# A change to a kernel

A Trainium2 kernel in Tile. Each change is traced through the code before it is run; then its result is given, and at the end why.

## The inputs

From the reference program:

~~~python
kernel_name = 'mk_sandwich_d1_jaxref_r4_2899e7'
_drawn_inputs = setup_inputs
def setup_inputs(seed: int=0):
    np.random.seed(seed)
    _w = jnp.asarray
    def _L0_attn_setup():
        import jax, jax.numpy as jnp
        import numpy as np
        B, S, DIM, HD = (64, 200, 256, 128)
        BASE = 10000.0
        def _rope(t, cos, sin):
            tr = t[..., 0::2]
            ti = t[..., 1::2]
            rr = tr * cos - ti * sin
            ri = tr * sin + ti * cos
            return jnp.stack([rr, ri], axis=-1).reshape(t.shape)
        key = jax.random.key(seed)
        ks = jax.random.split(key, 5)
        x = jax.random.normal(ks[0], (B, S, DIM), jnp.float32)
        si = DIM ** (-0.5)
        so = HD ** (-0.5)
        wq = jax.random.normal(ks[1], (HD, DIM), jnp.float32) * si
        wk = jax.random.normal(ks[2], (HD, DIM), jnp.float32) * si
        wv = jax.random.normal(ks[3], (HD, DIM), jnp.float32) * si
        wo = jax.random.normal(ks[4], (DIM, HD), jnp.float32) * so
        return {'x': x, 'wq': wq, 'wk': wk, 'wv': wv, 'wo': wo}
    _L0_attn_in = _L0_attn_setup()
    def _L0_ffn_setup():
        import jax, jax.numpy as jnp
        import numpy as np
        EPS = 1e-09
        RMS_EPS = 1e-06
        TOP_K = 2
        LOOPS = 2
        def _rmsnorm(x, w):
            var = jnp.mean(x * x, axis=-1, keepdims=True)
            return x * jax.lax.rsqrt(var + RMS_EPS) * w
        def _swiglu(x, w1, w3, w2):
            h = jax.nn.silu(x @ w1) * (x @ w3)
            return h @ w2
        key = jax.random.key(seed)
        ks = jax.random.split(key, 5)
        B, S, D, F, E = (4, 512, 256, 512, 8)
        z = jax.random.normal(ks[0], (B, S, D), dtype=jnp.float32)
        norm_w = jnp.ones((D,), dtype=jnp.float32)
        router_w = jax.random.normal(ks[1], (D, E), dtype=jnp.float32) * 0.02
        w1 = jax.random.normal(ks[2], (E, D, F), dtype=jnp.float32) * 0.02
        w3 = jax.random.normal(ks[3], (E, D, F), dtype=jnp.float32) * 0.02
        w2 = jax.random.normal(ks[4], (E, F, D), dtype=jnp.float32) * 0.02
        return {'z': z, 'norm_w': norm_w, 'router_w': router_w, 'w1': w1, 'w3': w3, 'w2': w2}
    _L0_ffn_in = _L0_ffn_setup()
    _d = {'L0_attn_x': _L0_attn_in['x'], 'L0_attn_wq': _L0_attn_in['wq'], 'L0_attn_wk': _L0_attn_in['wk'], 'L0_attn_wv': _L0_attn_in['wv'], 'L0_attn_wo': _L0_attn_in['wo'], 'L0_ffn_norm_w': _L0_ffn_in['norm_w'], 'L0_ffn_router_w': _L0_ffn_in['router_w'], 'L0_ffn_w1': _L0_ffn_in['w1'], 'L0_ffn_w3': _L0_ffn_in['w3'], 'L0_ffn_w2': _L0_ffn_in['w2']}
    _x0 = _d['L0_attn_x']
    _d['L0_attn_x'] = jax.random.normal(jax.random.fold_in(jax.random.key(seed), 1), (2, 2048, 256), dtype=_x0.dtype)
    del _x0
    return _d
def setup_inputs(seed=0):
    import zlib
    import numpy as np
    out = dict(_drawn_inputs(seed))
    spreads = {'L0_ffn_norm_w': (1.0, 0.6)}
    factors = {'L0_ffn_router_w': 4.253, 'L0_ffn_w1': 3.705, 'L0_ffn_w3': 3.655, 'L0_ffn_w2': 3.656}
    for name, (base, spread) in spreads.items():
        noise = np.random.default_rng([zlib.crc32(name.encode()), seed]).standard_normal(out[name].shape)
        drawn = base * np.exp(spread * noise) if base else spread * noise
        out[name] = jnp.asarray(drawn.astype(out[name].dtype))
    for name, factor in factors.items():
        out[name] = (out[name] * factor).astype(out[name].dtype)
    return out
~~~

## The kernel

This version passes the check below. Lines that stand in the diff are not repeated here, as marked.

~~~python
import math
from contextlib import ExitStack
import concourse.bass as bass
import concourse.tile as tile
from concourse import mybir
from concourse._compat import with_exitstack
from concourse.masks import make_identity
F32 = mybir.dt.float32
I32 = mybir.dt.int32
AF = mybir.ActivationFunctionType
ALU = mybir.AluOpType
AX = mybir.AxisListType
PSUM = bass.MemoryType.PSUM
DRAM = bass.MemoryType.DRAM
P = 128
G = 4
LN_EPS = 1e-5
RMS_EPS = 1e-6
TOPK_EPS = 1e-9
LOOPS = 2
TOP_K = 2
@with_exitstack
def attn_moe_kernel(
    ctx: ExitStack,
    tc: tile.TileContext,
    x: bass.AP,
    wq: bass.AP,
    wk: bass.AP,
    wv: bass.AP,
    wo: bass.AP,
    norm_w: bass.AP,
    router_w: bass.AP,
    w1: bass.AP,
    w3: bass.AP,
    w2: bass.AP,
    cos: bass.AP,
    sin: bass.AP,
    out: bass.AP,
):
    nc = tc.nc
    B, S, D = x.shape
    HD = wq.shape[0]
    E, _, F = w1.shape
    ND = D // P
    NF = F // P
    TB = G * P
    NT = S // P
    NBS = S // TB
    NB = B * NBS
# ... lines 50 to 55 stand in the diff
    left = dict(side="left")
    right = dict(side="right")
    const = ctx.enter_context(tc.tile_pool(name="const", bufs=1, **left))
    wpool = ctx.enter_context(tc.tile_pool(name="experts", bufs=1, **left))
    small = ctx.enter_context(tc.tile_pool(name="small", bufs=4, **left))
    dram = ctx.enter_context(tc.tile_pool(name="scratch", bufs=1, space=DRAM))
    big = ctx.enter_context(tc.tile_pool(name="big", bufs=2, **right))
    x1d = [
# ... lines 64 to 87 stand in the diff
        nc.vector.memset(order[:, e, :], float(E - e))
    ones = const.tile([P, P], F32, name="ones")
    nc.vector.memset(ones, 1.0)
    before = const.tile([P, P], F32, name="before")
    nc.gpsimd.affine_select(
        out=before,
        in_=ones,
        pattern=[[1, P]],
        compare_op=ALU.is_gt,
        fill=0.0,
        base=0,
        channel_multiplier=-1,
    )
# ... lines 101 to 112 stand in the diff
    def rsqrt(dst, src, eps):
        n = dst.shape[1]
# ... lines 115 to 124 stand in the diff
        rsqrt(rstd[:, :n], mv[:, :n, 1], LN_EPS)
        return mv, rstd
    def ln_apply(dst, src, mv, rstd, t):
        nc.vector.tensor_scalar(
            dst, src, mv[:, t, 0:1], rstd[:, t : t + 1], ALU.subtract, ALU.mult
        )
    def load_expert(e):
        a = ND * F
        nc.sync.dma_start(
            out=wall[:, e, :a].rearrange("p (c f) -> p c f", c=ND),
            in_=w1[e].rearrange("(c p) f -> p c f", p=P),
        )
        nc.sync.dma_start(
            out=wall[:, e, a : 2 * a].rearrange("p (c f) -> p c f", c=ND),
            in_=w3[e].rearrange("(c p) f -> p c f", p=P),
        )
        nc.sync.dma_start(
            out=wall[:, e, 2 * a :].rearrange("p (c d) -> p c d", c=NF),
            in_=w2[e].rearrange("(c p) d -> p c d", p=P),
        )
    class Turn:
# ... lines 146 to 168 stand in the diff
                        in1=router[0][:, e, :],
                        op0=ALU.mult,
                        op1=ALU.add,
                        scale=1.0,
# ... lines 173 to 182 stand in the diff
            oh = rpool.tile([P, E, NT], F32, tag=f"{tag}_oh", name=f"{tag}_oh")
            km = rpool.tile([P, 1, NT], F32, tag="km", name="km")
            nc.vector.tensor_reduce(m[:, 0, :], s.rearrange("p e t -> p t e"), AX.X, ALU.max)
            nc.vector.tensor_tensor(oh, s, m.to_broadcast(full), ALU.is_equal)
            nc.vector.tensor_mul(oh, oh, order)
            nc.vector.tensor_reduce(km[:, 0, :], oh.rearrange("p e t -> p t e"), AX.X, ALU.max)
            nc.vector.tensor_tensor(oh, oh, km.to_broadcast(full), ALU.is_equal)
            return m, oh
        def route(self, pool, tag):
            full = [P, E, NT]
            by_t = "p e t -> p t e"
            s = rpool.tile(full, F32, tag="sco", name="sco")
            m = rpool.tile([P, 1, NT], F32, tag="lgm", name="lgm")
            nc.vector.tensor_reduce(m[:, 0, :], self.lg.rearrange(by_t), AX.X, ALU.max)
            nc.vector.tensor_tensor(s, self.lg, m.to_broadcast(full), ALU.subtract)
            nc.scalar.activation(s, s, AF.Exp)
            nc.vector.tensor_reduce(m[:, 0, :], s.rearrange(by_t), AX.X, ALU.add)
            nc.vector.reciprocal(m, m)
            nc.vector.tensor_tensor(s, s, m.to_broadcast(full), ALU.mult)
            m1, oh1 = self.first_of_largest(s, "t1")
            s2 = rpool.tile(full, F32, tag="sco2", name="sco2")
            nc.vector.scalar_tensor_tensor(s2, oh1, -2.0, s, ALU.mult, ALU.add)
            m2, oh2 = self.first_of_largest(s2, "t2")
            den = rpool.tile([P, 1, NT], F32, tag="den", name="den")
# ... lines 207 to 226 stand in the diff
            nc.vector.tensor_tensor(
                posf, cum.rearrange("p e t -> p (e t)"), pc[:, 1, :], ALU.subtract
            )
            first = rpool.tile([P, E], F32, tag="first", name="first")
            num = rpool.tile([P, E, 1], F32, tag="num", name="num")
# ... lines 232 to 244 stand in the diff
            nc.vector.scalar_tensor_tensor(
                off[:, :, 0], off[:, :, 0], float(P), first, ALU.mult, ALU.subtract
            )
            nc.vector.tensor_tensor(pos, pos, off.to_broadcast(full), ALU.add)
            nc.vector.tensor_tensor(posf, posf, pc[:, 0, :], ALU.add)
            self.rows = []
            for k, oh in enumerate((oh1, oh2)):
                nc.vector.tensor_mul(oh, oh, pos)
                pf = rpool.tile([P, NT], F32, tag="pf", name="pf")
                nc.vector.tensor_reduce(pf, oh.rearrange(by_t), AX.X, ALU.add)
# ... lines 255 to 297 stand in the diff
                ln_apply(z[:, t, :], z[:, t, :], mv, rstd, t)
# ... lines 299 to 305 stand in the diff
    with tc.tile_pool(name="proj1", bufs=1, **right) as p1, tc.tile_pool(
        name="proj", bufs=2, **right
# ... lines 308 to 315 stand in the diff
            nc.scalar.dma_start(out=t, in_=w)
            wn.append(t)
        won = p1.tile([P, ND, HD], F32, name="won")
# ... lines 319 to 325 stand in the diff
        cs = p1.tile([P, NT, HD // 2], F32, name="cs")
        sn = p1.tile([P, NT, HD // 2], F32, name="sn")
        nc.scalar.dma_start(out=cs, in_=cos)
        nc.scalar.dma_start(out=sn, in_=sin)
        load_x(1)
        nc.scalar.dma_start(
            out=nw, in_=norm_w.rearrange("(o d) -> o d", o=1).to_broadcast([P, D])
# ... lines 333 to 356 stand in the diff
            hT = pp.tile([P, ND, TB], F32, tag="hT", name="hT")
            for c in range(ND):
                tp = ps_t.tile([P, G, P], F32, tag="tp", name="tp_h")
                for t in range(G):
                    nc.tensor.transpose(tp[:, t, :], h[:, t, c * P : (c + 1) * P], ident)
                nc.scalar.copy(hT[:, c, :].rearrange("p (t s) -> p t s", t=G), tp)
# ... lines 363 to 369 stand in the diff
                        lhsT=hT[:, c, t * P : (t + 1) * P],
                        rhs=wqkvT[:, c, :],
                        start=(c == 0),
                        stop=(c == ND - 1),
                    )
                nc.scalar.copy(vn[b][:, ti, :], pm[:, 2 * HD :])
                tc_ = pp.tile([P, 2, HD // 2, 2], F32, tag="rc", name="rc")
                ts_ = pp.tile([P, 2, HD // 2, 2], F32, tag="rs", name="rs")
                src = pm[:, : 2 * HD].rearrange("p (j f i) -> p j f i", j=2, i=2)
                shape = [P, 2, HD // 2, 2]
                nc.vector.tensor_tensor(
                    tc_, src, cs[:, ti, None, :, None].to_broadcast(shape), ALU.mult
                )
                nc.vector.tensor_tensor(
                    ts_, src, sn[:, ti, None, :, None].to_broadcast(shape), ALU.mult
                )
                dst = qk[:, t].rearrange("p j (f i) -> p j f i", i=2)
                nc.gpsimd.tensor_tensor(
                    dst[:, :, :, 0], tc_[:, :, :, 0], ts_[:, :, :, 1], ALU.subtract
                )
                nc.gpsimd.tensor_tensor(
                    dst[:, :, :, 1], tc_[:, :, :, 1], ts_[:, :, :, 0], ALU.add
                )
            return qk
        def transpose_qk(n, qk):
            b, g = divmod(n, NBS)
            for j in range(2):
                tp = ps_t.tile([P, G, P], F32, tag="tp", name="tp_qk")
                for t in range(G):
                    nc.tensor.transpose(tp[:, t, :], qk[:, t, j, :], ident)
                nc.any.tensor_copy(
                    qkT[b][:, j, g * TB : (g + 1) * TB].rearrange("p (t s) -> p t s", t=G), tp
                )
        waiting = None
        for n in range(NB):
            qk = project(n)
            if waiting is not None:
                transpose_qk(*waiting)
            waiting = (n, qk)
        transpose_qk(*waiting)
        tp = ps_t.tile([P, D], F32, tag="tp", name="tp_rw")
# ... lines 411 to 421 stand in the diff
    def spread_router(pool, tag):
        rwb = p_v.tile([P, E, D], F32, tag="v", name="rwb")
        for e in range(0, E, 2):
            tp = pool.tile([P, 2, D], F32, tag=tag, name="tp_rb")
            for j in range(2):
                pick = ident[:E, e + j : e + j + 1].to_broadcast([E, P])
                nc.tensor.matmul(tp[:, j, :], lhsT=pick, rhs=rwT, start=True, stop=True)
            nc.vector.tensor_copy(rwb[:, e : e + 2, :], tp)
        return rwb
    KC = 512
# ... lines 432 to 438 stand in the diff
        name="att_o", bufs=1, space=PSUM
    ) as ps_o:
        def scores(b, qi):
            m4 = small.tile([P, NKC], F32, tag="m4", name="m4")
            chunks = []
            for c in range(NKC):
                sc = ps_s.tile([P, KC], F32, tag="sc", name="sc")
                nc.tensor.matmul(
                    sc,
                    lhsT=qkT[b][:, 0, qi * P : (qi + 1) * P],
                    rhs=qkT[b][:, 1, c * KC : (c + 1) * KC],
                    start=True,
                    stop=True,
                )
                nc.vector.tensor_reduce(m4[:, c : c + 1], sc, AX.X, ALU.max)
                chunks.append(sc)
            nm = small.tile([P, 1], F32, tag="nm", name="nm")
            nc.vector.tensor_reduce(nm, m4, AX.X, ALU.max)
            nc.vector.tensor_scalar_mul(nm, nm, -SCALE)
            pr = []
            s4 = small.tile([P, NKC], F32, tag="s4", name="s4")
            for c in range(NKC):
                pc = pprob.tile([P, KC], F32, tag="pr", name="pr")
                nc.scalar.activation(
                    pc, chunks[c], AF.Exp, bias=nm, scale=SCALE, accum_out=s4[:, c : c + 1]
                )
                pr.append(pc)
            rs = small.tile([P, 1], F32, tag="rsum", name="rsum", bufs=8)
            nc.vector.tensor_reduce(rs, s4, AX.X, ALU.add)
            nc.vector.reciprocal(rs, rs)
            return pr, rs
        def values(b, prs, po, k0, k1):
            for kk in range(k0, k1, 2):
                tp = ps_t.tile([P, 2, QG, P], F32, tag="tp", name="tp_p")
                for j in range(2):
                    c, k = divmod((kk + j) * P, KC)
                    for i, (pr, _) in enumerate(prs):
# ... lines 476 to 515 stand in the diff
        for i in range(0, len(tiles), QG):
            b, q0 = tiles[i]
            prs, ready = ready, []
            po = ps_o.tile([P, QG * P], F32, tag="po", name="po")
            for j in range(QG):
                if i + QG + j < len(tiles):
                    ready.append(scores(*tiles[i + QG + j]))
                values(b, prs, po, j * NT // QG, (j + 1) * NT // QG)
            attention_out(b, q0, prs, po)
# ... lines 525 to 553 stand in the diff
            for c in range(ND):
# ... lines 555 to 560 stand in the diff
            )
            p1 = ps_h.tile([P, F], F32, tag="p1", name="p1")
            p3 = ps_h.tile([P, F], F32, tag="p3", name="p3")
            for j, ps in enumerate((p1, p3)):
                for c in range(ND):
                    o = j * A + c * F
                    nc.tensor.matmul(
                        ps,
                        lhsT=self.xT[:, c, :],
                        rhs=wall[:, bass.ds(self.e, 1), o : o + F].rearrange("p o f -> p (o f)"),
                        start=(c == 0),
                        stop=(c == ND - 1),
                    )
            a = fp.tile([P, F], F32, tag="a", name="a")
            nc.scalar.activation(a, p1, AF.Silu)
            self.g = fp.tile([P, F], F32, tag="g", name="g")
            nc.vector.tensor_tensor(self.g, a, p3, ALU.mult)
        def turn_hidden(self):
            tp = ps_g.tile([P, NF, P], F32, tag="tg", name="tg")
            for f in range(NF):
                nc.tensor.transpose(tp[:, f, :], self.g[:, f * P : (f + 1) * P], ident)
            self.gT = fp.tile([P, NF, P], F32, tag="gT", name="gT")
            nc.vector.tensor_copy(self.gT, tp)
        def mix(self):
            py = ps_x.tile([P, D], F32, tag="y", name="py")
            for f in range(NF):
                o = 2 * A + f * D
                nc.tensor.matmul(
                    py,
                    lhsT=self.gT[:, f, :],
                    rhs=wall[:, bass.ds(self.e, 1), o : o + D].rearrange("p o d -> p (o d)"),
                    start=(f == 0),
# ... lines 593 to 626 stand in the diff
    jobs[0].turned()
    for m in range(n + 2):
        if m + 3 < n:
            jobs[m + 3].load()
        if m < n:
            jobs[m].hidden()
        if 0 <= m - 1 < n:
            jobs[m - 1].turn_hidden()
        if m + 1 < n:
            jobs[m + 1].turned()
        if m - 2 >= 0:
            jobs[m - 2].mix()
        if m < n:
# ... lines 640 to 646 stand in the diff
        np.arange(0, hd, 2, dtype=np.float32) / np.float32(hd)
    )
    ang = np.zeros((seq, hd // 2), np.float32)
    ang[1:] = np.arange(seq - 1, dtype=np.float32)[:, None] * inv_freq[None, :]
    def by_tile(a):
        return np.ascontiguousarray(a.reshape(seq // P, P, hd // 2).transpose(1, 0, 2))
    return by_tile(np.cos(ang)), by_tile(np.sin(ang))
_INS = [
    "L0_attn_x",
    "L0_attn_wq",
    "L0_attn_wk",
    "L0_attn_wv",
    "L0_attn_wo",
    "L0_ffn_norm_w",
    "L0_ffn_router_w",
    "L0_ffn_w1",
    "L0_ffn_w3",
    "L0_ffn_w2",
]
def kernel(**inputs):
    import numpy as np
    import concourse.bacc as bacc
    from concourse.bass_utils import run_bass_kernel_spmd
    nc = bacc.Bacc("TRN2", target_bir_lowering=False, num_devices=1)
    arrays = {f"in_{name}": np.ascontiguousarray(inputs[name]) for name in _INS}
    _, seq, _ = inputs["L0_attn_x"].shape
    arrays["rope_cos"], arrays["rope_sin"] = _rope_tables(seq, inputs["L0_attn_wq"].shape[0])
    args = [
        nc.dram_tensor(name, a.shape, mybir.dt.from_np(a.dtype), kind="ExternalInput").ap()
        for name, a in arrays.items()
    ]
    args.append(
        nc.dram_tensor("out_0", inputs["L0_attn_x"].shape, F32, kind="ExternalOutput").ap()
    )
    with tile.TileContext(nc) as tc:
        attn_moe_kernel(tc, *args)
    r = run_bass_kernel_spmd(nc, [arrays], core_ids=[0])
    return r.results[0]["out_0"]
~~~

## The check

Each version is built for the chip and then run in the instruction-level simulator with its race detector on. The run must end, and the outputs must be finite and agree with the reference within bounds. A version can fail by a data race, a semaphore race, a deadlock, NaN or inf, wrong values, a read of memory that it has not written, or a refusal by the build. The simulator fills memory that was never written with NaN and refuses most reads of bytes that still belong to an earlier tile. Tile gives a tile its slot at its first write; tiles of one tag take their slots in the order in which the code first writes them, while other ready work may be reordered; a deadlock over slots is found when the kernel is built.

## Change 1, to the kernel above

~~~diff
--- before.py
+++ after.py
@@ -50,6 +50,8 @@
     SCALE = 1.0 / math.sqrt(HD)
     NX = TOP_K * NT + E - 1
     WE = 2 * ND * F + NF * D
+    R = D + E + 4
+    C_W, C_ID = D, D + E
     xb = x.rearrange("b s d -> (b s) d").rearrange("(n t p) d -> n p t d", t=G, p=P)
     x2 = x.rearrange("b s d -> (b s) d").rearrange("(n t p) d -> n p t d", t=2, p=P)
     ob = out.rearrange("b s d -> (b s) d").rearrange("(n t p) d -> n p t d", t=2, p=P)
@@ -64,24 +66,16 @@
         [dram.tile([P, 2, D], F32, name=f"x1d{b}_{i}", tag=f"x1d{b}_{i}") for i in range(NT // 2)]
         for b in range(B)
     ]
-    zd = [
-        [
-            [
-                dram.tile([P, 2, D], F32, name=f"zd{b}_{l}_{i}", tag=f"zd{b}_{l}_{i}")
-                for i in range(NT // 2)
-            ]
-            for l in range(LOOPS)
-        ]
-        for b in range(B)
-    ]
-    xs_d = [dram.tile([NX * P, D], F32, name=f"xs{b}", tag=f"xs{b}") for b in range(B)]
-    ys_d = [
-        [dram.tile([NX * P, D], F32, name=f"ys{b}_{l}", tag=f"ys{b}_{l}") for l in range(LOOPS)]
+    zd = [dram.tile([S + P, D], F32, name=f"zd{b}", tag=f"zd{b}") for b in range(B)]
+    def zrows(b, i):
+        return zd[b][2 * i * P : 2 * (i + 1) * P, :].rearrange("(t p) d -> p t d", p=P)
+    xs_d = [
+        [dram.tile([NX * P, R], F32, name=f"xs{b}_{l}", tag=f"xs{b}_{l}") for l in range(LOOPS)]
         for b in range(B)
     ]
     ident = const.tile([P, P], F32, name="ident")
     make_identity(nc, ident)
-    neg_half = const.tile([P, G], F32, name="neg_half")
+    neg_half = const.tile([P, NT], F32, name="neg_half")
     nc.vector.memset(neg_half, -0.5)
     order = const.tile([P, E, NT], F32, name="order")
     for e in range(E):
@@ -101,12 +95,17 @@
     steps = const.tile([P, E, NT], F32, name="steps")
     for t in range(NT):
         nc.vector.memset(steps[:, :, t], float(t * P))
-    tiles_i = const.tile([P, NX, E - 1], F32, name="tiles_i")
+    tiles_i = const.tile([P, NX, E], F32, name="tiles_i")
     for i in range(NX):
         nc.vector.memset(tiles_i[:, i, :], float(i))
-    one_row = const.tile([P, E * NT], F32, name="one_row")
-    nc.vector.memset(one_row, 1.0)
+    token = const.tile([P, NT], I32, name="token")
+    nc.gpsimd.iota(token, pattern=[[P, NT]], base=0, channel_multiplier=1)
     nw = const.tile([P, D], F32, name="nw")
+    csum = const.tile([P, E], F32, name="csum")
+    woT = const.tile([P, D + E], F32, name="woT")
+    mvs = [const.tile([P, 3, NT, 2], F32, name=f"mvs{b}") for b in range(B)]
+    rds = [const.tile([P, 3, NT], F32, name=f"rds{b}") for b in range(B)]
+    yw = [const.tile([P, NT, E], F32, name=f"yw{b}") for b in range(B)]
     rwT = const.tile([E, D], F32, name="rwT")
     p_v = ctx.enter_context(tc.tile_pool(name="values", bufs=2, **left))
     wall = wpool.tile([P, E, WE], F32, name="wall")
@@ -115,10 +114,15 @@
         v = small.tile([P, G], F32, tag="rs_v", name="rs_v")
         nc.vector.tensor_scalar_add(v[:, :n], src, eps)
         nc.gpsimd.tensor_tensor(dst, v[:, :n], neg_half[:, :n], ALU.pow)
-    def ln_stats(src, n):
+    def ln_stats(src, n, kept=None):
         st = small.tile([P, G, 6], F32, tag="ln_st", name="ln_st")
-        mv = small.tile([P, G, 2], F32, tag="ln_mv", name="ln_mv")
-        rstd = small.tile([P, G], F32, tag="ln_rstd", name="ln_rstd")
+        if kept is None:
+            mv = small.tile([P, G, 2], F32, tag="ln_mv", name="ln_mv")
+            rstd = small.tile([P, G], F32, tag="ln_rstd", name="ln_rstd")
+        else:
+            b, k, t0 = kept
+            mv = mvs[b][:, k, t0 : t0 + n, :]
+            rstd = rds[b][:, k, t0 : t0 + n]
         for t in range(n):
             nc.vector.bn_stats(st[:, t, :], src[:, t, :])
             nc.vector.bn_aggr(mv[:, t, :], st[:, t, :])
@@ -146,23 +150,69 @@
         def __init__(self, b, loop):
             self.b, self.loop = b, loop
         def start(self):
-            self.zn = big.tile([P, NT, D], F32, tag="big", name="zn")
+            self.zn = big.tile([P, NT, R], F32, tag="big", name="zn")
             self.lg = rpool.tile([P, E, NT], F32, tag="lg", name="lg", bufs=2)
-        def normed(self, z, i):
+            nc.vector.tensor_copy(self.zn[:, :, C_ID].bitcast(I32), token)
+        def load(self, i):
+            z = rpool.tile([P, 2, D], F32, tag="z", name="z", bufs=2)
+            nc.sync.dma_start(out=z, in_=zrows(self.b, i))
+            return z
+        def first_logits(self):
+            full = [P, NT, E]
+            def col(a):
+                return a.rearrange("p (t o) -> p t o", o=1).to_broadcast(full)
+            mx, my, m1 = (mvs[self.b][:, k, :, 0] for k in range(3))
+            rx, ry, r1 = (rds[self.b][:, k, :] for k in range(3))
+            sd = rpool.tile([P, NT], F32, tag="fl_sd", name="fl_sd")
+            sh = rpool.tile([P, NT], F32, tag="fl_sh", name="fl_sh")
+            self.rms = rpool.tile([P, NT], F32, tag="fl_rms", name="fl_rms")
+            acc = rpool.tile(full, F32, tag="cum", name="fl_acc")
+            tmp = rpool.tile(full, F32, tag="pos", name="fl_tmp")
+            ms = rpool.tile([P, NT], F32, tag="fl_ms", name="fl_ms")
+            nc.vector.tensor_mul(ms, mvs[self.b][:, 2, :, 1], r1)
+            nc.vector.tensor_mul(ms, ms, r1)
+            nc.vector.tensor_scalar_add(ms, ms, RMS_EPS)
+            nc.gpsimd.tensor_tensor(self.rms, ms, neg_half, ALU.pow)
+            nc.vector.scalar_tensor_tensor(
+                sd, mvs[self.b][:, 0, :, 1], LN_EPS, rx, ALU.add, ALU.mult
+            )
+            nc.vector.tensor_mul(sh, my, ry)
+            nc.vector.tensor_tensor(sh, mx, sh, ALU.subtract)
+            nc.vector.tensor_tensor(sh, sh, m1, ALU.subtract)
+            nc.vector.tensor_tensor(acc, vn[self.b][:, :, HD:], col(sd), ALU.mult)
+            nc.vector.tensor_tensor(tmp, yw[self.b], col(ry), ALU.mult)
+            nc.vector.tensor_add(acc, acc, tmp)
+            nc.vector.tensor_tensor(
+                tmp, csum.rearrange("p (o e) -> p o e", o=1).to_broadcast(full), col(sh), ALU.mult
+            )
+            nc.vector.tensor_add(acc, acc, tmp)
+            nc.vector.tensor_mul(sd, r1, self.rms)
+            nc.vector.tensor_tensor(self.lg.rearrange("p e t -> p t e"), acc, col(sd), ALU.mult)
+        def first_norm(self, z, i):
+            for t in range(2):
+                nc.vector.scalar_tensor_tensor(
+                    self.zn[:, 2 * i + t, :D],
+                    z[:, t, :],
+                    self.rms[:, 2 * i + t : 2 * i + t + 1],
+                    nw,
+                    ALU.mult,
+                    ALU.mult,
+                )
+        def norm(self, z, i):
             ss = small.tile([P, 2], F32, tag="ss", name="ss")
-            sq = rpool.tile([P, D], F32, tag="sq", name="sq")
+            sq = rpool.tile([P, D], F32, tag="junk", name="sq")
             for t in range(2):
                 nc.scalar.activation(sq, z[:, t, :], AF.Square, accum_out=ss[:, t : t + 1])
             nc.vector.tensor_scalar_mul(ss, ss, 1.0 / D)
             rstd = small.tile([P, 2], F32, tag="rms", name="rms")
             rsqrt(rstd, ss, RMS_EPS)
             for t in range(2):
-                zn = self.zn[:, 2 * i + t, :]
+                zn = self.zn[:, 2 * i + t, :D]
                 nc.vector.scalar_tensor_tensor(
                     zn, z[:, t, :], rstd[:, t : t + 1], nw, ALU.mult, ALU.mult
                 )
                 for e in range(E):
-                    pd = rpool.tile([P, D], F32, tag="pd", name="pd")
+                    pd = rpool.tile([P, D], F32, tag="junk", name="pd")
                     nc.vector.tensor_tensor_reduce(
                         out=pd,
                         in0=zn,
@@ -173,10 +223,6 @@
                         scalar=0.0,
                         accum_out=self.lg[:, e, 2 * i + t : 2 * i + t + 1],
                     )
-        def norm(self, i):
-            z = rpool.tile([P, 2, D], F32, tag="z", name="z", bufs=2)
-            nc.sync.dma_start(out=z, in_=zd[self.b][self.loop][i])
-            self.normed(z, i)
         def first_of_largest(self, s, tag):
             full = [P, E, NT]
             m = rpool.tile([P, 1, NT], F32, tag=f"{tag}_m", name=f"{tag}_m")
@@ -207,20 +253,20 @@
             nc.vector.tensor_add(den, m1, m2)
             nc.vector.tensor_scalar_add(den, den, TOPK_EPS)
             nc.vector.reciprocal(den, den)
-            self.wt = [
-                rpool.tile([P, NT], F32, tag=f"wt{k}", name=f"wt{k}", bufs=2) for k in range(2)
-            ]
-            nc.vector.tensor_mul(self.wt[0], m1[:, 0, :], den[:, 0, :])
-            nc.vector.tensor_mul(self.wt[1], m2[:, 0, :], den[:, 0, :])
             ch = rpool.tile(full, F32, tag="ch", name="ch")
             nc.vector.tensor_add(ch, oh1, oh2)
+            cw = self.zn[:, :, C_W : C_W + E]
+            nc.vector.tensor_tensor(s, s, ch, ALU.mult)
+            nc.vector.tensor_tensor(
+                cw, s.rearrange(by_t), den.rearrange("p o t -> p t o").to_broadcast([P, NT, E]), ALU.mult
+            )
             chf = ch.rearrange("p e t -> p (e t)")
             pc = pool.tile([P, 2, E * NT], F32, tag=tag, name="pc")
             nc.tensor.matmul(pc[:, 0, :], lhsT=before, rhs=chf, start=True, stop=True)
             nc.tensor.matmul(pc[:, 1, :], lhsT=ones, rhs=chf, start=True, stop=True)
             cum = rpool.tile(full, F32, tag="cum", name="cum")
             nc.vector.tensor_tensor_scan(
-                cum.rearrange("p e t -> p (e t)"), one_row, pc[:, 1, :], 0.0, ALU.mult, ALU.add
+                cum.rearrange("p e t -> p (e t)"), ones[:, : E * NT], pc[:, 1, :], 0.0, ALU.mult, ALU.add
             )
             pos = rpool.tile(full, F32, tag="pos", name="pos")
             posf = pos.rearrange("p e t -> p (e t)")
@@ -232,13 +278,13 @@
             nc.vector.memset(first[:, 0:1], 0.0)
             nc.vector.tensor_copy(first[:, 1:], cum[:, : E - 1, NT - 1])
             nc.vector.tensor_tensor(num[:, :, 0], cum[:, :, NT - 1], first, ALU.subtract)
-            more = rpool.tile(full, F32, tag="more", name="more")
+            more = rpool.tile(full, F32, tag="sco2", name="more")
             nc.vector.tensor_tensor(more, num.to_broadcast(full), steps, ALU.is_gt)
             nt = rpool.tile([P, E], F32, tag="nt", name="nt")
             nc.vector.tensor_reduce(nt, more, AX.X, ALU.add)
             end = rpool.tile([P, 1, E], F32, tag="end", name="end")
             nc.vector.tensor_tensor_scan(
-                end[:, 0, :], one_row[:, :E], nt, 0.0, ALU.mult, ALU.add
+                end[:, 0, :], ones[:, :E], nt, 0.0, ALU.mult, ALU.add
             )
             off = rpool.tile([P, E, 1], F32, tag="off", name="off")
             nc.vector.tensor_tensor(off[:, :, 0], end[:, 0, :], nt, ALU.subtract)
@@ -255,43 +301,30 @@
                 pi = rpool.tile([P, NT], I32, tag=f"row{k}", name=f"row{k}", bufs=2)
                 nc.vector.tensor_copy(pi, pf)
                 self.rows.append(pi)
-            past = rpool.tile([P, NX, E - 1], F32, tag="past", name="past")
+            past = rpool.tile([P, NX, E + 1], F32, tag="past", name="past")
+            nc.vector.memset(past[:, :, 0:1], 1.0)
             nc.vector.tensor_tensor(
-                past, tiles_i, end[:, :, : E - 1].to_broadcast([P, NX, E - 1]), ALU.is_ge
-            )
+                past[:, :, 1:], tiles_i, end.to_broadcast([P, NX, E]), ALU.is_ge
+            )
+            self.of = rpool.tile([P, NX, E], F32, tag="of", name="of", bufs=2)
+            nc.vector.tensor_tensor(self.of, past[:, :, :E], past[:, :, 1:], ALU.subtract)
             ef = rpool.tile([P, NX], F32, tag="ef", name="ef")
-            nc.vector.tensor_reduce(ef, past, AX.X, ALU.add)
+            nc.vector.tensor_reduce(ef, past[:, :, 1:E], AX.X, ALU.add)
             self.expert = rpool.tile([P, NX], I32, tag="expert", name="expert", bufs=2)
             nc.vector.tensor_copy(self.expert, ef)
         def scatter(self, t):
+            group = f"rows{self.b}_{self.loop}"
             for k in range(2):
-                nc.gpsimd.indirect_dma_start(
-                    out=xs_d[self.b],
+                i = nc.gpsimd.indirect_dma_start(
+                    out=xs_d[self.b][self.loop],
                     out_offset=bass.IndirectOffsetOnAxis(ap=self.rows[k][:, t : t + 1], axis=0),
                     in_=self.zn[:, t, :],
                     in_offset=None,
                 )
-        def combine(self, i):
-            z = cpool[0].tile([P, 2, D], F32, tag="zc", name="zc", bufs=2)
-            nc.sync.dma_start(out=z, in_=zd[self.b][self.loop][i])
-            for t in range(2):
-                for k in range(2):
-                    y = cpool[0].tile([P, D], F32, tag="yg", name="yg", bufs=4)
-                    nc.gpsimd.indirect_dma_start(
-                        out=y,
-                        out_offset=None,
-                        in_=ys_d[self.b][self.loop],
-                        in_offset=bass.IndirectOffsetOnAxis(
-                            ap=self.rows[k][:, 2 * i + t : 2 * i + t + 1], axis=0
-                        ),
-                    )
-                    zt = z[:, t, :]
-                    nc.vector.scalar_tensor_tensor(
-                        zt, y, self.wt[k][:, 2 * i + t : 2 * i + t + 1], zt, ALU.mult, ALU.add
-                    )
-            return z
+                tc.declare_no_dep(i.ins, group=group, reason="rows of different pairs")
+                tc.add_to_no_dep_group(group, i.ins)
         def store(self, z, i):
-            x1 = cpool[0].tile([P, 2, D], F32, tag="x1", name="x1", bufs=2)
+            x1 = fp.tile([P, 2, D], F32, tag="x1", name="x1", bufs=2)
             nc.sync.dma_start(out=x1, in_=x1d[self.b][i])
             mv, rstd = ln_stats(z, 2)
             for t in range(2):
@@ -299,7 +332,6 @@
             nc.gpsimd.tensor_tensor(z, z, x1, ALU.add)
             nc.sync.dma_start(out=ob[self.b * NT // 2 + i], in_=z)
     router = []
-    cpool = []
     turns = [[Turn(b, loop) for loop in range(LOOPS)] for b in range(B)]
     qkT = []
     vn = []
@@ -308,8 +340,7 @@
     ) as pp, tc.tile_pool(name="proj_t", bufs=3, space=PSUM) as ps_t, tc.tile_pool(
         name="proj_m", bufs=4, space=PSUM
     ) as ps_m:
-        wqkvT = p1.tile([P, ND, 3 * HD], F32, name="wqkvT")
-        woT = const.tile([P, D], F32, name="woT")
+        wqkvT = p1.tile([P, ND, 3 * HD + E], F32, name="wqkvT")
         wn = []
         for i, w in enumerate((wq, wk, wv)):
             t = p1.tile([P, D], F32, tag=f"wn{i}", name=f"wn{i}")
@@ -319,7 +350,7 @@
         nc.scalar.dma_start(out=won, in_=wo.rearrange("(c p) h -> p c h", p=P))
         xs = []
         def load_x(n):
-            t = pp.tile([P, G, D], F32, tag="x", name="x", bufs=3)
+            t = pp.tile([P, G, D], F32, tag="x", name="x", bufs=2)
             nc.sync.dma_start(out=t, in_=xb[n])
             xs.append(t)
         load_x(0)
@@ -333,24 +364,47 @@
         )
         rwn = p1.tile([P, ND, E], F32, name="rwn")
         nc.scalar.dma_start(out=rwn, in_=router_w.rearrange("(c p) e -> p c e", p=P))
+        nwc = p1.tile([P, ND, 1], F32, name="nwc")
+        with nc.allow_non_contiguous_dma("norm_w by partitions"):
+            nc.scalar.dma_start(out=nwc, in_=norm_w.rearrange("(c p o) -> p c o", p=P, o=1))
         for c in range(ND):
             tp = ps_t.tile([P, 3, P], F32, tag="tp", name="tp_w")
             for i in range(3):
                 nc.tensor.transpose(tp[:, i, :], wn[i][:, c * P : (c + 1) * P], ident)
-            nc.vector.tensor_copy(wqkvT[:, c, :].rearrange("p (i h) -> p i h", i=3), tp)
+            nc.vector.tensor_copy(wqkvT[:, c, : 3 * HD].rearrange("p (i h) -> p i h", i=3), tp)
+            nc.vector.tensor_scalar_mul(wqkvT[:, c, 3 * HD :], rwn[:, c, :], nwc[:, c, :])
         tp = ps_t.tile([P, ND, P], F32, tag="tp", name="tp_wo")
         for c in range(ND):
             nc.tensor.transpose(tp[:, c, :], won[:, c, :], ident)
-        nc.vector.tensor_copy(woT.rearrange("p (c d) -> p c d", c=ND), tp)
+        nc.vector.tensor_copy(woT[:, :D].rearrange("p (c d) -> p c d", c=ND), tp)
+        tp = ps_t.tile([P, 2, E], F32, tag="tp", name="tp_wr")
+        for c in range(ND):
+            nc.tensor.matmul(
+                tp[:, 0, :],
+                lhsT=won[:, c, :],
+                rhs=wqkvT[:, c, 3 * HD :],
+                start=(c == 0),
+                stop=(c == ND - 1),
+            )
+        for c in range(ND):
+            nc.tensor.matmul(
+                tp[:, 1, :],
+                lhsT=ones,
+                rhs=wqkvT[:, c, 3 * HD :],
+                start=(c == 0),
+                stop=(c == ND - 1),
+            )
+        nc.vector.tensor_copy(woT[:, D:], tp[:, 0, :])
+        nc.vector.tensor_copy(csum, tp[:, 1, :])
         def project(n):
             b, g = divmod(n, NBS)
             if g == 0:
                 qkT.append(big.tile([P, 2, S], F32, tag="big", name="qkT"))
-                vn.append(p_v.tile([P, NT, HD], F32, tag="v", name="v"))
+                vn.append(p_v.tile([P, NT, HD + E], F32, tag="v", name="v"))
             if n + 2 < NB:
                 load_x(n + 2)
             xt = xs[n]
-            mv, rstd = ln_stats(xt, G)
+            mv, rstd = ln_stats(xt, G, (b, 0, g * G))
             h = pp.tile([P, G, D], F32, tag="h", name="h", bufs=1)
             for t in range(G):
                 ln_apply(h[:, t, :], xt[:, t, :], mv, rstd, t)
@@ -363,7 +417,7 @@
             qk = pp.tile([P, G, 2, HD], F32, tag="qk", name="qk")
             for t in range(G):
                 ti = g * G + t
-                pm = ps_m.tile([P, 3 * HD], F32, tag="pm", name="pm")
+                pm = ps_m.tile([P, 3 * HD + E], F32, tag="pm", name="pm")
                 for c in range(ND):
                     nc.tensor.matmul(
                         pm,
@@ -411,11 +465,18 @@
         for c in range(ND):
             nc.tensor.transpose(tp[:E, c * P : (c + 1) * P], rwn[:, c, :], ident)
         nc.vector.tensor_copy(rwT, tp[:E, :])
-        zero = pp.tile([P, D], F32, tag="zero", name="zero", bufs=1)
+        zero = p1.tile([P, 1, R], F32, name="zero")
         nc.vector.memset(zero, 0.0)
+        nc.gpsimd.iota(
+            zero[:, :, C_ID].bitcast(I32), pattern=[[0, 1]], base=S, channel_multiplier=1
+        )
         for b in range(B):
-            for i in range(NX):
-                nc.sync.dma_start(out=xs_d[b][i * P : (i + 1) * P, :], in_=zero)
+            nc.sync.dma_start(out=zd[b][S:, :], in_=zero[:, 0, :D])
+            for l in range(LOOPS):
+                nc.sync.dma_start(
+                    out=xs_d[b][l].rearrange("(i p) r -> p i r", p=P),
+                    in_=zero.to_broadcast([P, NX, R]),
+                )
         for e in range(E):
             load_expert(e)
     rpool = ctx.enter_context(tc.tile_pool(name="route", bufs=1, **left))
@@ -432,7 +493,7 @@
     NKC = S // KC
     QG = 2
     with tc.tile_pool(name="prob", bufs=2 * QG * NKC - 4, **right) as pprob, tc.tile_pool(
-        name="probT", bufs=4, **right
+        name="probT", bufs=3, **right
     ) as ppt, tc.tile_pool(name="att", bufs=1, **right) as pa, tc.tile_pool(
         name="att_s", bufs=NKC, space=PSUM
     ) as ps_s, tc.tile_pool(name="att_t", bufs=2, space=PSUM) as ps_t, tc.tile_pool(
@@ -476,40 +537,42 @@
                         nc.tensor.transpose(tp[:, j, i, :], pr[c][:, k : k + P], ident)
                 pt = ppt.tile([P, 2, QG * P], F32, tag="pt", name="pt")
                 src = tp.rearrange("p j i s -> p j (i s)")
-                if kk % 4 == 2:
+                if kk % 8 == 6:
                     nc.scalar.copy(pt, src)
                 else:
                     nc.vector.tensor_copy(pt, src)
                 for j in range(2):
                     nc.tensor.matmul(
                         po,
-                        lhsT=vn[b][:, kk + j, :],
+                        lhsT=vn[b][:, kk + j, :HD],
                         rhs=pt[:, j, :],
                         start=(kk + j == 0),
                         stop=(kk + j == NT - 1),
                     )
         def attention_out(b, q0, prs, po):
             i2 = q0 // QG
-            xr = pa.tile([P, QG, D], F32, tag="xr", name="xr", bufs=2)
+            xr = pa.tile([P, QG, D], F32, tag="xr", name="xr")
             nc.sync.dma_start(out=xr, in_=x2[b * NT // 2 + i2])
             oT = pa.tile([P, QG * P], F32, tag="oT", name="oT")
             nc.scalar.copy(oT, po)
-            py = ps_o.tile([P, QG, D], F32, tag="py", name="py")
-            y = pa.tile([P, QG, D], F32, tag="y", name="y", bufs=2)
+            y = pa.tile([P, QG, D + E], F32, tag="y", name="y")
             for i, (_, rs) in enumerate(prs):
+                py = ps_o.tile([P, D + E], F32, tag="py" if i == 0 else "po", name="py")
                 nc.tensor.matmul(
-                    py[:, i, :], lhsT=oT[:, i * P : (i + 1) * P], rhs=woT, start=True, stop=True
-                )
-                nc.vector.tensor_scalar_mul(y[:, i, :], py[:, i, :], rs)
-            mv, rstd = ln_stats(y, QG)
+                    py, lhsT=oT[:, i * P : (i + 1) * P], rhs=woT, start=True, stop=True
+                )
+                nc.vector.tensor_scalar_mul(y[:, i, :], py, rs)
+            nc.vector.tensor_copy(yw[b][:, q0 : q0 + QG, :], y[:, :, D:])
+            y = y[:, :, :D]
+            mv, rstd = ln_stats(y, QG, (b, 1, q0))
             for i in range(QG):
                 ln_apply(y[:, i, :], y[:, i, :], mv, rstd, i)
             nc.gpsimd.tensor_tensor(xr, xr, y, ALU.add)
             nc.sync.dma_start(out=x1d[b][i2], in_=xr)
-            mv, rstd = ln_stats(xr, QG)
+            mv, rstd = ln_stats(xr, QG, (b, 2, q0))
             for i in range(QG):
                 ln_apply(y[:, i, :], xr[:, i, :], mv, rstd, i)
-            nc.sync.dma_start(out=zd[b][0][i2], in_=y)
+            nc.sync.dma_start(out=zrows(b, i2), in_=y)
         tiles = [(b, q) for b in range(B) for q in range(NT)]
         ready = [scores(*tiles[i]) for i in range(QG)]
         first = turns[0][0]
@@ -525,29 +588,27 @@
             if b == 1:
                 g = q0 // QG
                 if g == 0:
-                    router.append(spread_router(ps_o, "py"))
                     first.start()
+                    first.first_logits()
+                    first.route(ps_o, "py")
                 if g < 4:
-                    first.norm(2 * g)
-                    first.norm(2 * g + 1)
-                elif g == 4:
-                    first.route(ps_o, "py")
-                if g >= 5:
-                    for t in range(6 * (g - 5), min(NT, 6 * (g - 4))):
+                    for j in (2 * g, 2 * g + 1):
+                        first.first_norm(first.load(j), j)
+                    for t in range(4 * g, 4 * g + 4):
                         first.scatter(t)
     fp = ctx.enter_context(tc.tile_pool(name="ffn", bufs=2, **right))
     ps_h = ctx.enter_context(tc.tile_pool(name="ffn_h", bufs=2, space=PSUM))
     ps_g = ctx.enter_context(tc.tile_pool(name="ffn_g", bufs=2, space=PSUM))
     ps_x = ctx.enter_context(tc.tile_pool(name="ffn_x", bufs=1, space=PSUM))
     A = ND * F
-    cpool.append(fp)
     class Job:
         def __init__(self, turn, i):
             self.turn, self.i = turn, i
         def load(self):
-            self.x = fp.tile([P, D], F32, tag="xt", name="xt", bufs=4)
+            self.x = fp.tile([P, R], F32, tag="xt", name="xt", bufs=6)
             nc.sync.dma_start(
-                out=self.x, in_=xs_d[self.turn.b][self.i * P : (self.i + 1) * P, :]
+                out=self.x,
+                in_=xs_d[self.turn.b][self.turn.loop][self.i * P : (self.i + 1) * P, :],
             )
         def turned(self):
             tp = ps_x.tile([P, ND, P], F32, tag="tx", name="tx")
@@ -555,6 +616,18 @@
                 nc.tensor.transpose(tp[:, c, :], self.x[:, c * P : (c + 1) * P], ident)
             self.xT = fp.tile([P, ND, P], F32, tag="xT", name="xT")
             nc.scalar.copy(self.xT, tp)
+            self.w = small.tile([P, 1], F32, tag="w", name="w", bufs=6)
+            pick = small.tile([P, E], F32, tag="pick", name="pick")
+            nc.vector.tensor_tensor_reduce(
+                out=pick,
+                in0=self.x[:, C_W : C_W + E],
+                in1=self.turn.of[:, self.i, :],
+                op0=ALU.mult,
+                op1=ALU.add,
+                scale=1.0,
+                scalar=0.0,
+                accum_out=self.w,
+            )
         def hidden(self):
             self.e = nc.tensor.value_load(
                 self.turn.expert[0:1, self.i : self.i + 1], min_val=0, max_val=E - 1
@@ -593,34 +666,50 @@
                     stop=(f == NF - 1),
                 )
             y = fp.tile([P, D], F32, tag="y", name="y", bufs=3)
-            nc.scalar.copy(y, py)
-            nc.sync.dma_start(
-                out=ys_d[self.turn.b][self.turn.loop][self.i * P : (self.i + 1) * P, :], in_=y
+            nc.scalar.mul(y, py, self.w)
+            nc.gpsimd.indirect_dma_start(
+                out=zd[self.turn.b],
+                out_offset=bass.IndirectOffsetOnAxis(
+                    ap=self.x[:, C_ID : C_ID + 1].bitcast(I32), axis=0
+                ),
+                in_=y,
+                in_offset=None,
+                compute_op=ALU.add,
             )
     seq = [turns[b][loop] for loop in range(LOOPS) for b in range(B)]
     jobs = [Job(turn, i) for turn in seq for i in range(NX)]
     def prepare(k, i):
         nxt = seq[k + 1] if k + 1 < len(seq) else None
         last = seq[k - 1] if k > 0 else None
-        if nxt is not None and i == 2:
-            nxt.start()
-        if i >= 3 and (i - 3) % 2 == 0 and (i - 3) // 2 < NT // 2:
-            j = (i - 3) // 2
-            if last is None:
-                nxt.norm(j)
-            else:
-                z = last.combine(j)
-                if last.loop == LOOPS - 1:
-                    last.store(z, j)
+        if i == 0 and k == 0:
+            router.append(spread_router(ps_x, "tx"))
+        if i == 2:
+            if nxt is not None:
+                nxt.start()
+            if k == 0:
+                nxt.first_logits()
+                nxt.route(ps_x, "tx")
+        j = i - 6
+        if 0 <= j <= NT // 2:
+            src = nxt if nxt is not None else last
+            if j > 0:
+                if k == 0:
+                    nxt.first_norm(held[0], j - 1)
+                    nxt.scatter(2 * j - 2)
+                    nxt.scatter(2 * j - 1)
+                elif nxt is not None:
+                    nxt.norm(held[0], j - 1)
                 else:
-                    nc.sync.dma_start(out=zd[last.b][last.loop + 1][j], in_=z)
-                    nxt.normed(z, j)
-        if nxt is not None:
-            if i == 20:
+                    last.store(held[0], j - 1)
+            if j < NT // 2:
+                held[:] = [src.load(j)]
+        if 0 < k < len(seq) - 1:
+            if i == 17:
                 nxt.route(ps_x, "tx")
-            if 22 <= i < 22 + NT // 2:
-                nxt.scatter(2 * (i - 22))
-                nxt.scatter(2 * (i - 22) + 1)
+            if 19 <= i < 19 + NT // 2:
+                nxt.scatter(2 * (i - 19))
+                nxt.scatter(2 * (i - 19) + 1)
+    held = []
     n = len(jobs)
     for m in range(3):
         jobs[m].load()
@@ -640,7 +729,7 @@
             prepare(*divmod(m, NX))
     last = seq[-1]
     for j in range(NT // 2):
-        last.store(last.combine(j), j)
+        last.store(last.load(j), j)
 def _rope_tables(seq, hd):
     import numpy as np
     inv_freq = np.float32(1.0) / np.float32(10000.0) ** (
~~~

### Trace

1. Inventory in diff order.
   - Constants: R = 256+8+4 = 268, C_W = 256, C_ID = 264.
   - DRAM: `zd[b]` is one [S+P, D] tile and `xs_d[b][l]` is [NX*P, R]. `ys_d` is gone.
   - Const: `neg_half`, `tiles_i`, `token`, `csum`, `woT`, `mvs`, `rds` and `yw` are new or altered, and `one_row` is replaced by `ones`.
   - `ln_stats` can write kept statistics.
   - `Turn`: `zn` is [P, NT, R]. `load`, `first_logits` and `first_norm` are new, `norm` is altered, and `route` writes weights into `zn` and builds `of`. `scatter` uses a no-dep group, `combine` is gone, and `store` uses `fp`.
   - Projection: 392 columns, `nwc`, `tp_wr`, the new `vn` width, and the `zero` fill with ids.
   - Attention: `probT` has 3 bufs, `py` sits in tags py/po, and `yw` and `zrows` are written.
   - Jobs: `xt` has 6 bufs, plus `w`, `pick` and a scatter-add into `zd`. The schedule in `prepare` is new.

2. Are the first logits the right algebra? With h = (x-mx)rx, x = h/rx + mx. The row is x + (y-my)ry, then minus m1, times r1. `sd = (var+eps)*rx` equals 1/rx. `sh = mx - my*ry - m1` multiplies `csum`, the column sums given by the `ones` matmul. `woT[:, D:]` is `won` contracted over d with the scaled router. The variance of z is var*r1*r1, which `ms` forms before RMS_EPS. The terms agree with the direct computation up to rounding.

3. Do those sources exist before the read? `vn[b][:, ti, :]` takes `pm[:, 256:392]`, 136 columns, matching HD+E. `mvs` k=0 is written by `project` in groups of 4 tiles, k=1 and k=2 by `attention_out` in twos. For b=0, `first.first_logits()` follows the first output of b=1, so tiles 0..15 are done. For b=1 it is at k=0, i=2, after attention. `rwb` takes a `v` slot at k=0, i=0. The slot is that of `vn[0]`, whose last reader was turn 0's logits, while `vn[1]` keeps its own. This closes.

4. PSUM: `pm` is 392*4 = 1568 B and `py` 264*4 = 1056 B, each within a bank. Projection uses 3+4 banks, attention 4+2+2, ffn 4+2+2. `py` for i=1 takes tag `po` after `scalar.copy(oT, po)` has read the old one, so no cycle arises. `tp_wr` has two groups in one bank, but the first has stopped before the second starts, and by the Trainium skill's page on PSUM a starting matmul clears bits and not data. Both halves survive.

5. Are the scatter-add indices unique within one DMA? The skill's page on DMA says a repeated row keeps only one addend. Real rows of a job belong to one expert, which holds a token once. Padding rows hold S+p from `base=S, channel_multiplier=1`, distinct over p and inside S+128 rows. Their weight columns are zero, so they add zero. Successive adds touch the same tile `zd[b]` and carry no no-dep mark, so Tile orders them.

6. Is `zd` read at the right time? The turns run (0,0), (1,0), (0,1), (1,1). The last mix of turn k is at m = 39(k+1)+1. The next load of that batch is at i=6, m = 39(k+1)+6, after it in code. Turn (0,1) starts adding at k=2, when the norm loads of k=1 are past. `store` at k=3 reads `zd[0]`, and the tail reads `zd[1]`. This closes.

7. Slots: `xt` is live from the load at m+3 to the mix at m-2, jobs m-2..m+3, which is 6 and equals bufs. `w` lives from m+1 to m-2, 4 of 6. `of` and `expert` have 2, and a third is written at i=17 of the following turn, when the oldest jobs are finished. `held` holds one `z` with a second being read, 2 of 2. No deadlock appears here.

8. Is the no-dep group safe? It removes ordering only between scatters of one turn, whose token/expert rows are distinct positions. The zero fill and `Job.load` are outside the group, so their dependences stay.

9. Who writes every byte that the scatter reads? The reader is `in_=self.zn[:, t, :]`, all 268 columns. Writers of `zn`:
   - `start`: `self.zn[:, :, C_ID]`, column 264.
   - `first_norm` / `norm`: `:D`, columns 0..255.
   - `route`: `C_W : C_W + E`, columns 256..263.

   That covers 0..264. Columns 265, 266 and 267 have no writer in any of these lines. The `zero` memset covers all R columns, but of a different SBUF tile, and fills only DRAM.

10. What lies in those columns? `zn` takes tag `big` with `qkT`, two slots of at least 16*268*4 = 17152 B. At `first.start()` the third `big` tile takes the slot of `qkT[0]`, which filled bytes 0..16383. For t=0 the unwritten bytes are 1060..1071, all written by `qkT[0]`. For t=7 they are 8564..8575, the same. For t=15 they are 17140..17151, beyond `qkT`, so never written. The first `first.scatter(0)` at g=0 of b=1 therefore reads bytes 1060..1071 that still belong to `qkT[0]`.

11. Could the read be harmless because no job consumes columns 265..267? `Job` uses 0..263 and 264 only, so values would be unaffected and NaN would not spread. The check, however, refuses the read itself, and the DMA's source pattern includes these columns. Printed lines hold no fill of `zn`, and `start` and `scatter` appear complete. The suspicion stands.

12. Remaining legality: `memset`, `iota` and bitcasts act on SBUF. `ALU.pow` on GpSimd reads SBUF. The accumulate is issued from GpSimd, which the skill's DMA page requires. The SBUF total is left open here.

13. Weighing: the algebra, schedule, slot counts and scatter-add indices close. The one open fault is independent of schedule: the first scatter of `zn` reads three columns per tile that were never written in this tile. The forecast is a refused read at that indirect DMA during attention of batch 1. A smaller chance remains that a plain move of unused bytes is tolerated.

Verdict before the run: it reads memory that it has not written, or goes out of bounds (chance of passing: 14 in 100).

### Result

The version read memory that it had not written, or went out of bounds.

~~~text
RuntimeError: Attempt to read data for sbuf tensor zn_2515 (id: 446) accessed memory that's potentially conflicting with
  - qkT_241 (line 402, id: 36)
~~~

## Trying a fix

Step 10 found this. `zn_2515` is the tile whose whole rows `scatter` reads, and `qkT_241` is the slot's earlier owner. Columns 265 to 267 lack a writer. A fill in `start` serves every turn and keeps R at 268, so the row layout stays.

~~~diff
--- before.py
+++ after.py
@@ -154,4 +154,5 @@
             self.lg = rpool.tile([P, E, NT], F32, tag="lg", name="lg", bufs=2)
             nc.vector.tensor_copy(self.zn[:, :, C_ID].bitcast(I32), token)
+            nc.vector.memset(self.zn[:, :, C_ID + 1 :], 0.0)
         def load(self, i):
             z = rpool.tile([P, 2, D], F32, tag="z", name="z", bufs=2)
~~~

With columns 0 to 255 from the norms, 256 to 263 from `route`, 264 from `token` and 265 to 267 from the memset, all 268 are written before each scatter. The fill needs no new space and waits for the same slot. What remains is what the refusal hid: races around the no-dep group or the accumulating DMAs, and rounding of the first logits that could flip a top-2 choice. Chance of passing: 72 in 100.

The patched version passed the check.

The pass confirms that the three padding columns were the fault and that the refusal hid no second one in this check; the patched version was not run on a chip. The patch cures the fault: the memset gives every scattered column a writer, for one more Vector instruction per turn. It gives up no part of the change. `R = D + E + 1` would drop the padding instead; no run tested that.

## Why change 1 failed

The deciding rule comes from the check's description: most reads of bytes that still belong to an earlier tile are refused, whether or not a later instruction uses them. Before the change `zn` had D columns, and `normed` wrote each row whole through `self.zn[:, 2 * i + t, :]`, so the scatter found no unwritten byte.

By the code only the checker objects: the three columns go into `xs_d` and back into `self.x`, while jobs use columns 0 to 264 only. Stale finite or NaN bytes there would reach no result; not run on a chip.

The trace in hindsight. The cause was reached before the run. Step 9 decided it by listing the writers of `zn` against the full-row read, and step 10 gave the earlier owner; both hold. The result settles the doubt left in steps 11 and 13, whether the check tolerates a plain move of unused bytes: it does not. Step 12 left the SBUF total open; the build went through for the failing and the patched version, so space was not the fault. The pass of the patched version also bears out the algebra of step 2, within the check's bounds.

To carry over. When a row is widened to carry extra fields and a DMA moves the whole row, add up the column ranges of all writers of that SBUF tile against the full width, padding columns included, even if no consumer uses them.
